# A change to a kernel

A Trainium2 kernel in raw Bass. Each change is traced through the code before it is run; then its result is given, and at the end why.

## The inputs

The reference program's inputs, by name, type and shape:

~~~text
x: float32 [128, 32, 128]
itok_B_0_15: int32 [128]
itok_B_0_8: int32 [128]
L0_cond_weights: float32 [16, 128, 128]
L0_cond_b: float32 [16, 128]
L0_ffn_w_router: float32 [16, 128]
L0_ffn_gate_up_proj: float32 [16, 128, 512]
L0_ffn_down_proj: float32 [16, 256, 128]
L0_ffn_w_gate: float32 [256, 128]
L0_ffn_w_up: float32 [256, 128]
L0_ffn_w_down: float32 [128, 256]
L1_cond_W1: float32 [10, 128, 32]
L1_cond_b1: float32 [10, 32]
L1_cond_W2: float32 [10, 32, 128]
L1_cond_b2: float32 [10, 128]
L1_cond_gamma: float32 [10, 128]
L1_cond_beta: float32 [10, 128]
L1_ffn_router_w: float32 [128, 8]
L1_ffn_w1: float32 [8, 128, 512]
L1_ffn_b1: float32 [8, 512]
L1_ffn_w2: float32 [8, 512, 128]
L1_ffn_b2: float32 [8, 128]
L1_ffn_sw1: float32 [128, 512]
L1_ffn_sb1: float32 [512]
L1_ffn_sw2: float32 [512, 128]
L1_ffn_sb2: float32 [128]
~~~

## The kernel

This version passes the check below. Parts that the changes do not touch are left out, as marked.

~~~python
import concourse.bass as bass
from concourse import mybir
from contextlib import ExitStack
def adaln_moe_two_layers(
    nc: bass.Bass,
    x: bass.AP,
    subj: bass.AP,
    lang: bass.AP,
    c0_w: bass.AP,
    c0_b: bass.AP,
    f0_router: bass.AP,
    f0_gate_up: bass.AP,
    f0_down: bass.AP,
    f0_sh_gate: bass.AP,
    f0_sh_up: bass.AP,
    f0_sh_down: bass.AP,
    c1_w1: bass.AP,
    c1_b1: bass.AP,
    c1_w2: bass.AP,
    c1_b2: bass.AP,
    c1_gamma: bass.AP,
    c1_beta: bass.AP,
# ... lines 23 to 32 left out
):
# ... lines 34 to 37 left out
    ALU = mybir.AluOpType
    ACT = mybir.ActivationFunctionType
    AX = mybir.AxisListType
    ds = bass.ds
    P = 128
    T, H = x.shape
    B = subj.shape[1]
    S = T // B
    NSUB = c0_w.shape[0]
    E0, _, F0x2 = f0_gate_up.shape
    F0 = F0x2 // 2
    C0 = F0 // P
    NLANG = c1_b2.shape[0]
    A = c1_w1.shape[1] // NLANG
    E1, _, F1 = f1_w1.shape
    C1 = F1 // P
    TOP_K = 2
    CAP = min(max(4, -(-TOP_K * 5 * T // (4 * E1))), T)
    SHARED_SCALE = 0.1
    LN_EPS = 1e-5
    BIG = 2.0 ** 120
    TINY = 1.1920929e-07
    NT = T // P
    G = 4
    NG = NT // G
    GB = G * P // S
    GP = G * P
    QB = P // S
    NBLK = NT + E0 - 1
    NBLKP = -(-NBLK // 4) * 4
    U = 2
    UP = U * P
    GPE = CAP // UP
    NQ = E1 * GPE
    ROW = H + 1
    FAR = 65536
    DROP = 16384
    HID = NLANG * A
    NCH = -(-HID // P)
    TAIL = HID - (NCH - 1) * P
    LASTK = TAIL + NLANG
    KROWS = [P] * (NCH - 1) + [LASTK]
    assert CAP % UP == 0 and TAIL % 32 == 0 and NG % 2 == 0 and E1 % 2 == 0 and GPE % 2 == 1
    rows0 = nc.dram_tensor("rows0", (NBLKP * P, ROW), fp32).ap()
    back0 = nc.dram_tensor("back0", (T, H), fp32).ap()
    rows1 = nc.dram_tensor("rows1", (E1 * CAP, ROW), fp32).ap()
    back1 = nc.dram_tensor("back1", (TOP_K * T, H), fp32).ap()
# ... lines 85 to 91 left out
    with ctx:
        def sb(name, shape, dt=fp32):
            return ctx.enter_context(nc.sbuf_tensor(name, shape, dt))
        def sem(name):
            return ctx.enter_context(nc.semaphore(name))
        acc = sb("acc", [P, NT, H])
        featT = sb("featT", [P, T])
        disp = sb("disp", [P, NT, ROW])
        with ExitStack() as layer0:
            def sb0(name, shape, dt=fp32):
                return layer0.enter_context(nc.sbuf_tensor(name, shape, dt))
# ... lines 103 to 105 left out
            with nc.sbuf_tensor("w_raw", [P, E0 * F0x2], fp32) as w_raw:
# ... lines 107 to 115 left out
        NX = GPE
# ... lines 117 to 129 left out
        rt0 = sb("rt0", [P, E0])
        rt1 = sb("rt1", [P, E1])
# ... lines 132 to 138 left out
        sw2 = sb("sw2", [P, C1, H])
        sb1 = sb("sb1", [P, C1])
        sb2 = sb("sb2", [P, H])
        xT = [sb(f"xT{k}", [P, GP]) for k in range(2)]
        act = [sb(f"act{k}", [P, C1, GP]) for k in range(2)]
        sil = sb("sil", [P, C0, GP])
        b1r = [sb(f"b1r{k}", [P, C1]) for k in range(2)]
        b2r = [sb(f"b2r{k}", [P, H]) for k in range(2)]
        blk_x = [sb(f"blk_x{s}", [P, ROW]) for s in range(4)]
        act0, act1 = (a[:, C0:C1, :].rearrange("p c t -> p (c t)") for a in act)
        assert 4 * H + 2 * F0 <= (C1 - C0) * GP
        blk_y = [act0[:, s * H:(s + 1) * H] for s in range(4)]
        blk_i = [sb(f"blk_i{s}", [P, 1], i32) for s in range(8)]
        blk_xh = [sb(f"blk_xh{k}", [P, P], fp32r) for k in range(2)]
        blk_xl = [sb(f"blk_xl{k}", [P, P], fp32r) for k in range(2)]
        blk_s = [act0[:, 4 * H + k * F0:4 * H + (k + 1) * F0] for k in range(2)]
        blk_a = [act1[:, k * F0:(k + 1) * F0] for k in range(2)]
        blk_aT = [act1[:, (2 + k) * F0:(3 + k) * F0] for k in range(2)]
        grp_i = [sb(f"grp_i{k}", [P, U], i32) for k in range(NX)]
        zrow = sb("zrow", [P, 1032])
        ident = sb("ident", [P, P])
# ... lines 160 to 175 left out
        RT = NT // 4
        assert RT % G == 0
        W = NT * E0
        assert W == NT * TOP_K * E1 and W == 512
        lg = sb("lg", [P, W])
# ... lines 181 to 186 left out
        before = sb("before", [P, E1], bf16)
# ... lines 188 to 212 left out
        PS = [ctx.enter_context(nc.psum_tensor(f"PS{i}", [P, 512], fp32)) for i in range(8)]
# ... lines 214 to 216 left out
        ld_tab = sem("ld_tab")
# ... lines 218 to 226 left out
        poolk = sem("poolk")
# ... lines 228 to 232 left out
        pe_xt = sem("pe_xt")
        xT_done = sem("xT_done")
        pe_c = sem("pe_c")
        condA = sem("condA")
        condD = sem("condD")
        pe_ht = sem("pe_ht")
        hT_done = sem("hT_done")
        pe_l = sem("pe_l")
        lg_done = sem("lg_done")
        pe_tok = sem("pe_tok")
        tok_done = sem("tok_done")
        mx0 = sem("mx0")
        sg0 = sem("sg0")
        mk0 = sem("mk0")
        pe_rank0 = sem("pe_rank0")
        slots0 = sem("slots0")
        blocks0 = sem("blocks0")
        scaled = sem("scaled")
        sc0 = sem("sc0")
# ... lines 252 to 277 left out
        b_var = sem("b_var")
        b_std = sem("b_std")
        b_nb = sem("b_nb")
        b_nm = sem("b_nm")
        b_nt = sem("b_nt")
        b_xn = sem("b_xn")
        b_lg = sem("b_lg")
        b_lc = sem("b_lc")
        b_rk = sem("b_rk")
        b_bt = sem("b_bt")
        b_tk = sem("b_tk")
        ex_in = sem("ex_in")
        ex_out = sem("ex_out")
        mk1 = sem("mk1")
        pe_rank1 = sem("pe_rank1")
        slots1 = sem("slots1")
        codes0 = sem("codes0")
        codes1 = sem("codes1")
        sc1 = [[sem(f"sc1_{k}{h}") for h in range(2)] for k in range(2)]
# ... lines 297 to 320 left out
        mm = nc.tensor.matmul
        def at(ap, i):
            return ap[i] if isinstance(i, int) else ap[ds(i, 1)].squeeze(0)
        def residual(ops, eng, n):
            eng.wait_ge(y0_ld[n % 4], 16 * (n // 4 + 1))
            a = acc[:, n * G:(n + 1) * G, :]
            ops.tensor_tensor(a, a, y0g[n % 4][:, :, :], ALU.add).then_inc(x1_done, 1)
        def split_rounds(n):
            return range(max(n - 3, 0) * (E0 // 2) // (NG - 2), max(n - 2, 0) * (E0 // 2) // (NG - 2))
        def tile(buf, i):
            return buf[:, i * P:(i + 1) * P]
        @block.sync
# ... lines 333 to 375 left out
            def load_block(j, s, first=False):
                if not first:
                    sp.wait_ge(e_xt, j - 3)
                    sp.wait_ge(e_ix, j - 3)
                sp.dma_start(blk_x[s][:, :], at(rows0_b, j)).then_inc(bx_ld[s], 16)
# ... lines 381 to 392 left out
            def load_weights(e, k, split=None):
                if split is not None:
                    sp.wait_ge(w_sp, split)
                sp.dma_start(w1r[k][:, :], at(f1_w1, e)).then_inc(w_ld[k], 16)
            def load_rest(e, k, free_at=None):
                if free_at is not None:
                    sp.wait_ge(q_oc, free_at)
                sp.dma_start(w2r[k][:, :, :], at(f1_w2, e).rearrange("(c p) h -> p c h", p=P)).then_inc(wb_ld[k], 16)
                sp.dma_start(b1r[k][:, :], at(f1_b1, e)).then_inc(wb_ld[k], 16)
                sp.dma_start(b2r[k][:, :], f1_b2[ds(e, 1), :].partition_broadcast(P)).then_inc(wb_ld[k], 16)
            def load_group(m, k, first=False):
                if not first:
                    sp.wait_ge(q_xt, m - (NX - 1))
                    sp.wait_ge(q_ix, m - (NX - 1))
                sp.dma_start(grp_x[k][:, :, :], at(rows1_q, m)).then_inc(gx_ld[k], 16)
# ... lines 408 to 437 left out
        def _(pool):
            gp = nc.gpsimd
            gp.memset(ident[:, :], 0.0).then_inc(poolk, 1)
            pool.wait_ge(poolk, 1)
            gp.affine_select(out=ident[:, :], in_=ident[:, :], compare_op=ALU.not_equal, fill=1.0,
                             base=0, pattern=[[-1, P]], channel_multiplier=1).then_inc(poolk, 1)
            gp.memset(zrow[:, :], 0.0).then_inc(poolk, 1)
            gp.memset(tri[:, :], -1.0).then_inc(poolk, 1)
            gp.memset(ones_b[:, :], 1.0).then_inc(poolk, 1)
            gp.memset(rst[:, :], 1.0).then_inc(poolk, 1)
            gp.memset(rst1[:, :], 1.0).then_inc(poolk, 1)
            pool.wait_ge(poolk, 7)
            gp.affine_select(out=tri[:, :], in_=tri[:, :], compare_op=ALU.is_ge, fill=0.0,
                             base=0, pattern=[[-1, P]], channel_multiplier=1).then_inc(poolk, 1)
            gp.memset(rst[:, :].rearrange("p (e i) -> p e i", i=NT)[:, :, 0:1], 0.0).then_inc(poolk, 1)
            gp.memset(rst1[:, :].rearrange("p (e i) -> p e i", i=RT)[:, :, 0:1], 0.0).then_inc(poolk, 1)
            gp.iota(rowI[:, :], pattern=[[1, 1]], base=0, channel_multiplier=1).then_inc(poolk, 1)
            gp.iota(codes[:, :], pattern=[[-P, NT]], base=FAR, channel_multiplier=-1,
                    allow_small_or_imprecise_dtypes=True).then_inc(poolk, 1)
# ... lines 457 to 461 left out
                    allow_small_or_imprecise_dtypes=True).then_inc(poolk, 1)
            gp.iota(colL[:, 0:HID], pattern=[[1, NLANG], [0, A]], base=0, channel_multiplier=0,
                    allow_small_or_imprecise_dtypes=True).then_inc(poolk, 1)
            gp.iota(colL[:, HID:NCH * P], pattern=[[1, NCH * P - HID]], base=0, channel_multiplier=0,
                    allow_small_or_imprecise_dtypes=True).then_inc(poolk, 1)
            gp.memset(ones_f[:, :], 1.0).then_inc(poolk, 1)
            gp.memset(epsc[:, :], LN_EPS).then_inc(poolk, 1)
            pool.wait_ge(poolk, 19)
            gp.tensor_copy(disp[:, :, H:ROW], codes[:, :].unsqueeze(2)).then_inc(codes0, 1)
            for e in range(E0):
                cols = slice(e * F0x2, (e + 1) * F0x2)
                pool.wait_ge(g_hi, e + 1)
                gp.tensor_tensor(w_gul[:, cols], w_raw[:, cols], w_guh[:, cols].bitcast(fp32),
                                 ALU.subtract).then_inc(g_lo, 1)
            pool.wait_ge(zero0, 16 * (NBLKP // 4))
            pool.wait_ge(codes0, 1)
            for t in range(NT):
                if t % (NT // 2) == 0:
                    pool.wait_ge(slots0, t // (NT // 2) + 1)
                if t % G == 0:
                    pool.wait_ge(scaled, t + G)
                gp.indirect_dma_start(rows0, bass.IndirectOffsetOnAxis(ap=slot[:, 0, t:t + 1], axis=0),
                                      disp[:, t, :], None, bounds_check=NBLKP * P - 1,
                                      oob_is_err=False).then_inc(sc0, 16)
            last_token = pool.to_reg(T - 1)
            with pool.Fori(0, NBLKP // 8) as it:
                for c in range(8):
                    s = c % 4
                    pool.wait_ge(e_oc, it * 8 + (c + 1))
                    pool.sem_inc(pool_turn)
                    gp.indirect_dma_start(back0, bass.IndirectOffsetOnAxis(ap=blk_i[c][:, 0:1], axis=0),
                                          blk_y[s][:, :], None, bounds_check=last_token,
                                          oob_is_err=False).then_inc(by_st[s], 16)
            pool.wait_ge(acc0, NG)
            pool.wait_ge(x1_done, 2)
            for n in range(2, NG):
                residual(gp, pool, n)
            pool.wait_ge(zero1, 16 * (E1 * CAP // (4 * P) + TOP_K * T // (8 * P)))
            HT = NT // 2
            for k in range(TOP_K):
                for t in range(NT):
                    if k == 0 and t % RT == 0:
                        pool.wait_ge(slots1, t // RT + 1)
                        pool.wait_ge(b_tk, (t + RT) // G)
                    if k == 1 and t == 0:
                        pool.wait_ge(slots1, NT // RT + 1)
                    gp.indirect_dma_start(rows1, bass.IndirectOffsetOnAxis(ap=slot[:, k, t:t + 1], axis=0),
                                          disp[:, t, :], None, bounds_check=E1 * CAP - 1,
                                          oob_is_err=False).then_inc(sc1[k][t // HT], 16)
                    if (k, t) in ((0, NT - 8), (1, HT - 8)):
                        h = k
                        pool.wait_ge(sc1[0][h], 16 * HT)
                        half = slice(h * HT, (h + 1) * HT)
                        gp.tensor_scalar(disp[:, half, H:ROW], codes[:, half].unsqueeze(2), float(-T), None,
                                         ALU.add).then_inc(codes1, 1)
                        pool.wait_ge(codes1, h + 1)
            last_row = pool.to_reg(TOP_K * T - 1)
            with pool.Fori(0, E1 // 2) as it:
                for v in range(2 * GPE):
                    k = v % 2
                    pool.wait_ge(q_oc, it * (2 * GPE) + (v + 1))
                    pool.sem_inc(pool_turn)
                    for u in range(U):
# ... lines 525 to 528 left out
        def _(eng):
            sc = nc.scalar
            def cp(dst, src):
                return sc.activation(dst, src, ACT.Copy)
            eng.dma_start(c0w[:, :].rearrange("p (s h) -> p s h", s=NSUB),
                          c0_w.rearrange("s p h -> p s h")).then_inc(ld_c0w, 16)
            eng.preload_act_table(ACT.Sigmoid)
            def copy_x(n):
                eng.wait_ge(pe_xt, n + 1)
                cp(xT[n % 2][:, :], PS[0][:, :]).then_inc(xT_done, 1)
            copy_x(0)
            for n in range(NG + 1):
                if n < NG:
                    if n + 1 < NG:
                        copy_x(n + 1)
                    for b in range(2):
                        eng.wait_ge(pe_c, QB * n + b + 1)
                        cp(condS[b * S:(b + 1) * S, :, :],
                           PS[1 + b][0:S, :].rearrange("p (i h) -> p i h", h=H)).then_inc(condA, 1)
                if n >= 1:
                    eng.wait_ge(pe_tok, n)
                    cp(disp[:, (n - 1) * G:n * G, 0:H],
                       PS[7][:, :].rearrange("p (i h) -> p i h", h=H)).then_inc(tok_done, 1)
                    for r in split_rounds(n):
                        eng.wait_ge(g_ld[r], 16)
                        for e in (2 * r, 2 * r + 1):
                            cp(w_guh[:, e * F0x2:(e + 1) * F0x2],
                               w_raw[:, e * F0x2:(e + 1) * F0x2]).then_inc(g_hi, 1)
            eng.wait_ge(mx0, 1)
            sc.activation(score[:, :], m1[:, :], ACT.Sigmoid).then_inc(sg0, 1)
            eng.preload_act_table(ACT.Silu)
            eng.wait_ge(sg0, 1)
            eng.wait_ge(tok_done, NG)
            for n in range(NG):
                for c in range(C0):
                    eng.wait_ge(pe_gu, 2 * C0 * n + 2 * c + 1)
                    if n >= 1:
                        eng.wait_ge(act_done, C0 * (n - 1) + c + 1)
                    sc.activation(sil[:, c, :], PS[2 * c][:, :], ACT.Silu).then_inc(sil_done, 1)
                for t in range(n * 2 * G, min((n + 1) * 2 * G, NT)):
                    sc.activation(disp[:, t, 0:H], disp[:, t, 0:H], ACT.Copy,
                                  scale=score[:, t:t + 1]).then_inc(scaled, 1)
            def copy_xT(j, k):
                eng.wait_ge(e_xt, j + 1)
                cp(blk_xh[k][:, :], PS[5 + k][:, 0:P]).then_inc(e_xc, 1)
            def silu(j, k):
                eng.wait_ge(e_gu, j + 1)
                sc.activation(blk_s[k][:, :], PS[k][:, 0:F0], ACT.Silu).then_inc(e_sl, 1)
            def copy_aT(j, k):
                eng.wait_ge(e_ta, j + 1)
                cp(blk_aT[k][:, :], PS[2 + k][:, 0:F0]).then_inc(e_at, 1)
            def act_stage(j, k, first=False, last=False):
                if not last:
                    copy_xT(j + 1, 1 - k)
                silu(j, k)
                if not first:
                    copy_aT(j - 1, 1 - k)
# ... lines 586 to 590 left out
                    act_stage(it * 4 + (4 + s), s % 2)
            for j in range(NBLKP - 4, NBLKP):
                act_stage(j, j % 2, last=j == NBLKP - 1)
            copy_aT(NBLKP - 1, (NBLKP - 1) % 2)
            eng.wait_ge(ld_l1, 16 * (2 * (NCH - 1) + 8))
            def copy_x1(n):
                eng.wait_ge(b_xt, n + 1)
                cp(xh[n % 2][:, :], PS[0][:, :]).then_inc(b_xc, 1)
            def copy_rows(m):
                eng.wait_ge(b_bt, m + 1)
                cp(disp[:, m * G:(m + 1) * G, 0:H],
                   PS[6][:, :].rearrange("p (i h) -> p i h", h=H)).then_inc(b_tk, 1)
            def shared1_silu(n):
                for c in range(C1):
                    eng.wait_ge(s_gu, C1 * n + c + 1)
                    eng.wait_ge(b_w2, NG)
                    if n >= 2:
                        eng.wait_ge(s_dn, n - 1)
                    sc.activation(act[n % 2][:, c, :], PS[c][:, :], ACT.Silu,
                                  bias=sb1[:, c:c + 1]).then_inc(s_sl, 1)
            copy_x1(0)
            for n in range(NG + 2):
# ... lines 613 to 629 left out
                if 1 <= n < NG + 1:
                    eng.wait_ge(b_nb, n)
                    for i in range(G):
                        ins = sc.activation(nrm[k][:, i, :], nrm[k][:, i, :], ACT.Identity,
                                            scale=rstd[k][:, i:i + 1], bias=nmr[k][:, i:i + 1])
                    ins.then_inc(b_nm, 1)
                if n == NG:
                    eng.preload_act_table(ACT.Silu)
# ... lines 638 to 643 left out
            def q_copy(q, k):
                eng.wait_ge(q_xt, q + 1)
                cp(xh[k][:, 0:UP], PS[0][:, 0:UP]).then_inc(q_xc, 1)
            def q_silu(q, k, e, biases=None):
                if biases is not None:
                    eng.wait_ge(wb_ld[e], biases)
                for c in range(C1):
                    if c % 2 == 0:
                        eng.wait_ge(q_gu, q * (C1 // 2) + (c // 2 + 1))
                    sc.activation(act[k][:, c, 0:UP], PS[1 + k * (C1 // 2) + c // 2][:, (c % 2) * UP:(c % 2 + 1) * UP],
                                  ACT.Silu, bias=b1r[e][:, c:c + 1]).then_inc(q_sl, 1)
            def q_stage(q, b, it48=0, last=False):
                if not last:
                    q_copy(q + 1, (b + 1) % 2)
                q_silu(q, b % 2, b // GPE % 2,
                       it48 + (b // (2 * GPE) + 1) * 48 if b % GPE == 0 else None)
# ... lines 660 to 673 left out
        def _(dve):
            v = nc.vector
            chain = [0]
            def link(ins):
                chain[0] += 1
                ins.then_inc(dch, 1)
                dve.wait_ge(dch, chain[0])
            def bc(ap, shape):
                return ap.to_broadcast(shape)
# ... lines 683 to 689 left out
            link(v.tensor_scalar(other[:, :], colL[:, :], rowF[0:NLANG, :], -BIG, ALU.not_equal, ALU.mult))
            dve.wait_ge(ld_tab, 16 * 7)
            link(v.tensor_scalar(hot0[:, :], subjI[:, :], rowF[0:NSUB, :], None, ALU.is_equal))
            link(v.tensor_scalar(hot1[:, :], langI[:, :], rowF[0:NLANG, :], None, ALU.is_equal))
            link(v.tensor_copy(hot1b[:, :], hot1[:, :]))
            v.engine_nop().then_inc(dve_ready, 1)
            def first_max(vals, ne, keys, out, i0, n):
                shape = [P, n, ne]
                w3 = lambda a: a[:, i0 * ne:(i0 + n) * ne].rearrange("p (i e) -> p i e", e=ne)
                top, best = m1[:, i0:i0 + n], m3[:, i0:i0 + n]
                link(v.tensor_reduce(top, w3(vals), AX.X, ALU.max))
                link(v.tensor_tensor(w3(keys), w3(vals), bc(top.unsqueeze(2), shape), ALU.is_equal))
                link(v.tensor_tensor(w3(keys), w3(keys), bc(revE[:, E0 - ne:E0].unsqueeze(1), shape), ALU.mult))
                link(v.tensor_reduce(best, w3(keys), AX.X, ALU.max))
                link(v.tensor_tensor(out, w3(keys), bc(best.unsqueeze(2), shape), ALU.is_equal))
# ... lines 705 to 707 left out
            for n in range(NG + 1):
# ... lines 709 to 719 left out
                                      PS[1 + b][0:S, :].rearrange("p (i h) -> p i h", h=H)).then_inc(condD, 1)
                if n == 0:
                    dve.wait_ge(pe_tab, 1)
                    link(v.tensor_copy(c0bT[:, :], PS[6][:, 0:B]))
                    link(v.tensor_copy(gamT[:, :], PS[6][:, B:2 * B]))
                    link(v.tensor_copy(betT[:, :], PS[6][:, 2 * B:3 * B]))
                    v.engine_nop().then_inc(tab_done, 1)
                if n >= 1:
                    dve.wait_ge(pe_l, n)
                    v.tensor_copy(lg[:, m * G * E0:n * G * E0], PS[6][:, 0:G * E0]).then_inc(lg_done, 1)
                    if n * G % RT == 0:
                        dve.wait_ge(lg_done, n)
                        first_max(lg, E0, t1, by_t(mask[:, :], NT)[:, n * G - RT:n * G, :], n * G - RT, RT)
            def glu0(n):
                for c in range(C0):
                    dve.wait_ge(sil_done, C0 * n + c + 1)
                    dve.wait_ge(pe_gu, 2 * C0 * n + 2 * c + 2)
                    if n >= 2:
                        dve.wait_ge(pe_dn, n - 1)
                    v.tensor_tensor(act[n % 2][:, c, :], PS[2 * c + 1][:, :], sil[:, c, :],
                                    ALU.mult).then_inc(act_done, 1)
            def add0(n):
                dve.wait_ge(pe_dn, n + 1)
                a = acc[:, n * G:(n + 1) * G, :]
                v.tensor_tensor(a, a, PS[4][:, :].rearrange("p (i h) -> p i h", h=H), ALU.add).then_inc(acc0, 1)
# ... lines 745 to 756 left out
            HN = NT // 2
# ... lines 758 to 776 left out
            def index(c, turn):
                dve.wait_ge(bx_ld[c % 4], turn * 32 + (c // 4 + 1) * 16)
                v.tensor_scalar(blk_i[c][:, :], blk_x[c % 4][:, H:ROW], -1.0, float(FAR), ALU.mult,
                                ALU.add).then_inc(e_ix, 1)
            def low(j, k):
                dve.wait_ge(e_xc, j + 1)
                v.tensor_tensor(blk_xl[k][:, :], PS[5 + k][:, 0:P], blk_xh[k][:, :].bitcast(fp32),
                                ALU.subtract).then_inc(e_xl, 1)
            def glu(j, k):
                dve.wait_ge(e_sl, j + 1)
                v.tensor_tensor(blk_a[k][:, :], PS[k][:, F0:F0x2], blk_s[k][:, :], ALU.mult).then_inc(e_ac, 1)
            def result(j, s, stored=None):
                dve.wait_ge(e_dn, j + 1)
                if stored is not None:
                    dve.wait_ge(by_st[s], stored)
                v.tensor_copy(blk_y[s][:, :], PS[4 if s % 2 == 0 else 7][:, 0:H]).then_inc(e_oc, 1)
            def dve_stage(j, c, turn=0, stored=None):
                if not (isinstance(j, int) and j + 1 == NBLKP):
                    low(j + 1, (c + 1) % 2)
                index(c, turn)
                glu(j, c % 2)
                if not (isinstance(j, int) and j < 2):
                    result(j - 2, (c - 2) % 4, stored)
# ... lines 800 to 810 left out
            WE = NT * E1
            L3 = [P, NT, E1]
            def choice_slots(k, i0, n, pos):
                cols = slice(k * WE + i0 * E1, k * WE + (i0 + n) * E1)
                link(v.scalar_tensor_tensor(out=keep[:, cols], in0=pos, scalar=float(CAP), in1=mask[:, cols],
                                            op0=ALU.is_lt, op1=ALU.mult))
                link(v.tensor_tensor(et(t3[:, cols], n), et(pos, n), bc(baseE[:, :].unsqueeze(2), [P, E1, n]),
                                     ALU.add))
                if k == 0:
                    v.engine_nop().then_inc(b_rk, 1)
                link(v.tensor_tensor(t3[:, cols], t3[:, cols], keep[:, cols], ALU.mult))
                link(v.tensor_reduce(slotF[:, k, i0:i0 + n], by_t(t3[:, cols], n), AX.X, ALU.add))
                v.tensor_scalar(slot[:, k, i0:i0 + n], slotF[:, k, i0:i0 + n], float(DROP), None,
                                ALU.add).then_inc(slots1, 1)
            def first_choices(r):
                cols = slice(r * RT * E1, (r + 1) * RT * E1)
                first_max(lg, E1, t2, by_t(mask[:, cols], RT), r * RT, RT)
                link(v.tensor_tensor_scan(seen[:, cols], rst1[:, :], mask[:, cols], 0.0, ALU.mult, ALU.add))
                v.engine_nop().then_inc(mk1, 1)
            def first_slots(r):
                dve.wait_ge(pe_rank1, r + 1)
                last = et(seen[:, r * RT * E1:(r + 1) * RT * E1], RT)[:, :, RT - 1]
                if r == 0:
                    link(v.tensor_copy(before[:, :], last))
                else:
                    link(v.tensor_tensor(before[:, :], before[:, :], last, ALU.add))
                choice_slots(0, r * RT, RT, PS[7][:, WE:WE + RT * E1])
            def x1_low(n):
                dve.wait_ge(b_xc, n + 1)
                if n >= 2:
                    dve.wait_ge(b_w1, NCH * (n - 1))
                v.tensor_tensor(xl[n % 2][:, :], PS[0][:, :], xh[n % 2][:, :].bitcast(fp32),
                                ALU.subtract).then_inc(b_xl, 1)
            dve.wait_ge(ld_l1, 16 * (2 * (NCH - 1) + 8))
            link(v.tensor_copy(a_w1h[:, :], a_w1[:, :]))
            v.tensor_tensor(a_w1l[:, :], a_w1[:, :], a_w1h[:, :].bitcast(fp32), ALU.subtract).then_inc(b_ws, 1)
            link(v.tensor_copy(sw1h[:, :], sw1[:, :]))
            v.tensor_tensor(sw1l[:, :], sw1[:, :], sw1h[:, :].bitcast(fp32), ALU.subtract).then_inc(b_ws, 1)
            def split_features(n):
                dve.wait_ge(b_w1, NCH * min(NG - 1 + n, NG))
                if n >= 2:
                    dve.wait_ge(s_gu, C1 * (n - 1))
                f = featT[:, n * GP:(n + 1) * GP]
                link(v.tensor_copy(xh[n % 2][:, :], f))
                v.tensor_tensor(xl[n % 2][:, :], f, xh[n % 2][:, :].bitcast(fp32), ALU.subtract).then_inc(s_sp, 1)
# ... lines 856 to 858 left out
            for n in range(NG + 3):
# ... lines 860 to 865 left out
                if 1 <= n < NG + 1:
# ... lines 867 to 877 left out
                    for i in range(G):
                        ins = v.bn_aggr(mv[:, i, :], bn6[:, i, :])
                    ins.then_inc(b_var, 1)
                if 2 <= n < NG + 2:
                    g = n - 2
# ... lines 883 to 887 left out
                                    ALU.add).then_inc(b_xn, 1)
                if 1 <= n < NG + 1:
                    dve.wait_ge(b_std, n)
                    link(v.reciprocal(rstd[k][:, :], rstd[k][:, :]))
                    v.scalar_tensor_tensor(out=nmr[k][:, :], in0=mv[:, :, 0], scalar=-1.0, in1=rstd[k][:, :],
                                           op0=ALU.mult, op1=ALU.mult).then_inc(b_nb, 1)
                if n >= 3:
                    m = n - 3
                    dve.wait_ge(b_lg, m + 1)
                    v.tensor_copy(lg[:, m * G * E1:(m + 1) * G * E1], PS[7][:, 0:G * E1]).then_inc(b_lc, 1)
                    if (m + 1) * G % RT == 0:
                        dve.wait_ge(b_lc, m + 1)
                        first_choices((m + 1) * G // RT - 1)
            def add1(n):
                dve.wait_ge(s_dn, n + 1)
                a = acc[:, n * G:(n + 1) * G, :]
                link(v.scalar_tensor_tensor(out=a, in0=PS[4][:, :].rearrange("p (i h) -> p i h", h=H),
                                            scalar=SHARED_SCALE, in1=a, op0=ALU.mult, op1=ALU.add))
                v.tensor_tensor(a, a, bc(sb2[:, :].unsqueeze(1), [P, G, H]), ALU.add).then_inc(s_ac, 1)
# ... lines 907 to 943 left out
            def q_index(k, turn):
                dve.wait_ge(gx_ld[k], turn * 16 + 16)
                v.tensor_scalar(grp_i[k][:, :], grp_x[k][:, :, H], -1.0, float(FAR), ALU.mult,
                                ALU.add).then_inc(q_ix, 1)
            def q_low(q, k):
                dve.wait_ge(q_xc, q + 1)
                v.tensor_tensor(xl[k][:, 0:UP], PS[0][:, 0:UP], xh[k][:, 0:UP].bitcast(fp32),
                                ALU.subtract).then_inc(q_xl, 1)
            def split_weights(k, loaded, e2):
                dve.wait_ge(w_ld[k], loaded)
                v.tensor_copy(w1h[k][:, :], w1r[k][:, :]).then_inc(w_sp, 1)
                dve.wait_ge(w_sp, e2 + 1)
                v.tensor_tensor(w1l[k][:, :], w1r[k][:, :], w1h[k][:, :].bitcast(fp32), ALU.subtract).then_inc(w_sp, 1)
            def q_result(q, k, e, turn=None):
                dve.wait_ge(q_dn, q + 1)
                if turn is not None:
                    dve.wait_ge(gy_st[k], turn * (16 * U))
                v.tensor_tensor(grp_y[k][:, :, :], PS[5 + k][:, 0:UP].rearrange("p (u h) -> p u h", h=H),
                                bc(b2r[e][:, :].unsqueeze(1), [P, U, H]), ALU.add).then_inc(q_oc, 1)
            def q_stage(q, b, it2=0, itg=0, it4=0, it16=0):
                if not (isinstance(q, int) and q + 2 >= NQ):
                    q_index((b + 2) % NX, it2 + (b + 2) // NX)
                    q_low(q + 2, b % 2)
                q_result(q, b % 2, b // GPE % 2, itg + b // 2 if b >= 2 else None)
                if b % (2 * GPE) == 1:
                    split_weights(1, it16 + 16 * (b // (2 * GPE) + 1), it4 + (b // (2 * GPE) * 4 + 2))
                if b % (2 * GPE) == GPE + 1 and not (isinstance(q, int) and q + GPE >= NQ):
                    split_weights(0, it16 + 16 * (b // (2 * GPE) + 2), it4 + (b // (2 * GPE) * 4 + 4))
# ... lines 972 to 995 left out
        def _(pe):
            def tr(dst, src, k=P):
                return nc.tensor.transpose(dst, src, ident[0:k, 0:k])
            def x_in(n):
                pe.wait_ge(x_ld[n], 16)
                if n >= 1:
                    pe.wait_ge(xT_done, n)
                for i in range(G):
                    last = tr(tile(PS[0], i), acc[:, n * G + i, :])
                last.then_inc(pe_xt, 1)
            def keep_busy(bank, n):
                for _ in range(n):
                    mm(bank[:, :], ident[:, :], zrow[:, 0:512], start=True, stop=True)
# ... lines 1009 to 1012 left out
            for n in range(NG + 1):
# ... lines 1014 to 1040 left out
                if n == 0:
                    pe.wait_ge(dve_ready, 2)
                    pe.wait_ge(ld_tab, 16 * 7)
                    mm(PS[6][:, 0:B], c0bs[:, :], hot0[:, :], start=True, stop=True)
                    mm(PS[6][:, B:2 * B], gam[:, :], hot1[:, :], start=True, stop=True)
                    mm(PS[6][:, 2 * B:3 * B], bet[:, :], hot1[:, :], start=True, stop=True).then_inc(pe_tab, 1)
                if n >= 1:
                    m = n - 1
                    pe.wait_ge(hT_done, n)
                    if m >= 1:
                        pe.wait_ge(lg_done, m)
                        pe.wait_ge(tok_done, m)
                    for i in range(G):
                        last = mm(PS[6][:, i * E0:(i + 1) * E0], tile(featT, m * G + i), rt0[:, :],
                                  start=True, stop=True)
                    last.then_inc(pe_l, 1)
                    for i in range(G):
                        last = tr(tile(PS[7], i), tile(featT, m * G + i))
                    last.then_inc(pe_tok, 1)
            def shared0_up(n):
                for c in range(C0):
                    for w, b in ((shg, 2 * c), (shu, 2 * c + 1)):
                        if n >= 1:
                            pe.wait_ge(act_done, C0 * (n - 1) + c + 1)
                        mm(PS[b][:, :], w[:, c * P:(c + 1) * P], featT[:, n * GP:(n + 1) * GP],
                           start=True, stop=True).then_inc(pe_gu, 1)
            def shared0_down(n):
                pe.wait_ge(act_done, C0 * (n + 1))
                if n >= 1:
                    pe.wait_ge(acc0, n)
                for i in range(G):
                    for c in range(C0):
                        last = mm(tile(PS[4], i), tile(act[n % 2][:, c, :], i), shd[:, c, :],
                                  start=c == 0, stop=c == C0 - 1)
                last.then_inc(pe_dn, 1)
            pe.wait_ge(ld_sh0, 48)
            shared0_up(0)
            pe.wait_ge(mk0, 1)
            pe.wait_ge(poolk, 19)
            mm(PS[6][:, 0:E0], ones_b[:, :], seen[:, :].rearrange("p (e i) -> p e i", i=NT)[:, :, NT - 1],
               start=True, stop=True).then_inc(pe_rank0, 1)
            mm(PS[5][:, :], tri[:, :], mask[:, :], start=True, stop=False)
            mm(PS[5][:, :], ones_b[:, :], seen[:, :], start=False, stop=True).then_inc(pe_rank0, 1)
            for n in range(1, NG):
                shared0_up(n)
                shared0_down(n - 1)
            shared0_down(NG - 1)
            def x_tr(j, s, turn, k):
                pe.wait_ge(bx_ld[s], turn * 16 + 16)
                tr(PS[5 + k][:, 0:P], blk_x[s][:, 0:H]).then_inc(e_xt, 1)
            def gate_up(j, k, off):
                pe.wait_ge(e_xl, j + 1)
                high, low = (w[:, ds(off, F0x2)] for w in (w_guh, w_gul))
                mm(PS[k][:, :], blk_xh[k][:, :], high, start=True, stop=False)
                mm(PS[k][:, :], blk_xh[k][:, :], low, start=False, stop=False)
                mm(PS[k][:, :], blk_xl[k][:, :], high, start=False, stop=True).then_inc(e_gu, 1)
            def a_tr(j, k):
                pe.wait_ge(e_ac, j + 1)
                for c in range(C0):
                    last = tr(tile(PS[2 + k], c), tile(blk_a[k], c))
                last.then_inc(e_ta, 1)
            def down(j, k, off, first=False):
                pe.wait_ge(e_at, j + 1)
                if not first:
                    pe.wait_ge(e_oc, j - 1)
                for c in range(C0):
                    last = mm(PS[4 if k == 0 else 7][:, 0:H], blk_aT[k][:, c * P:(c + 1) * P],
                              w_dn[:, ds(off + c * H, H)], start=c == 0, stop=c == C0 - 1)
                last.then_inc(e_dn, 1)
            def offsets(j, n):
                _, vals = nc.values_load_multi_w_load_instructions(
                    w_at[0:1, ds(j, n), :].rearrange("o j k -> o (j k)"), engines=(mybir.EngineType.PE,), min_val=0,
                    max_val=(E0 - 1) * max(F0x2, C0 * H),
                    skip_runtime_bounds_check_because="a count of at most E0 - 1, times the stride")
                return vals[0::2], [nc.s_assert_within(
                    v, 0, (E0 - 1) * C0 * H, skip_runtime_bounds_check_because="the down weights' stride")
                    for v in vals[1::2]]
            pe.wait_ge(acc0, NG)
            pe.wait_ge(blocks0, 1)
            pe.wait_ge(slots0, 2)
            pe.wait_ge(tok_done, NG)
            pe.wait_ge(g_lo, E0)
            pe.wait_ge(ld_dn, 16)
            def pe_stages(j0, turn, offs_g, offs_d):
                for i in range(len(offs_g)):
                    j = j0 + i
                    static = isinstance(j, int)
                    if not (static and j == NBLKP - 1):
                        x_tr(j + 1, (i + 1) % 4, turn + (i + 1) // 4, (i + 1) % 2)
                    gate_up(j, i % 2, offs_g[i])
                    if not (static and j < 2):
                        down(j - 2, i % 2, offs_d[i], first=static and j < 4)
                    if not (static and j < 1):
                        a_tr(j - 1, (i + 1) % 2)
# ... lines 1135 to 1145 left out
            def x1_in(n):
                pe.wait_ge(x1_done, n + 1)
                if n >= 1:
                    pe.wait_ge(b_xl, n)
                for i in range(G):
                    last = tr(tile(PS[0], i), acc[:, n * G + i, :])
                last.then_inc(b_xt, 1)
            WE = NT * E1
            def rank1(r):
                cols = slice(r * RT * E1, (r + 1) * RT * E1)
                pos = PS[7][:, WE:WE + RT * E1]
                pe.wait_ge(mk1, r + 1)
                pe.wait_ge(b_lc, (r + 1) * RT // G)
                mm(pos, tri[:, :], mask[:, cols], start=True, stop=False)
                last = mm(pos, ones_b[:, :], seen[:, cols], start=False, stop=r == 0)
                if r:
                    last = mm(pos.rearrange("p (e i) -> p e i", i=RT), ones_b[:, :],
                              before[:, :].unsqueeze(2).to_broadcast([P, E1, RT]), start=False, stop=True)
                last.then_inc(pe_rank1, 1)
            def shared1_up(n, chunks=range(C1)):
                pe.wait_ge(s_sp, n + 1)
                for c in chunks:
                    if n >= 1:
                        pe.wait_ge(s_sl, C1 * (n - 1) + c + 1)
                    high, low = sw1h[:, c * P:(c + 1) * P], sw1l[:, c * P:(c + 1) * P]
                    mm(PS[c][:, :], high, xh[n % 2][:, :], start=True, stop=False)
                    mm(PS[c][:, :], high, xl[n % 2][:, :], start=False, stop=False)
                    mm(PS[c][:, :], low, xh[n % 2][:, :], start=False, stop=True).then_inc(s_gu, 1)
# ... lines 1174 to 1176 left out
            for n in range(NG + 3):
# ... lines 1178 to 1220 left out
                    last.then_inc(b_nt, 1)
                if n >= 3:
                    m = n - 3
                    pe.wait_ge(b_xn, m + 1)
                    if m >= 1:
                        pe.wait_ge(b_lc, m)
                        if m * G >= RT:
                            pe.wait_ge(b_rk, m * G // RT)
                        pe.wait_ge(b_tk, m)
                    for i in range(G):
                        last = mm(PS[7][:, i * E1:(i + 1) * E1], tile(featT, m * G + i), rt1[:, :],
                                  start=True, stop=True)
                    last.then_inc(b_lg, 1)
                    for i in range(G):
                        last = tr(tile(PS[6], i), tile(featT, m * G + i))
                    last.then_inc(b_bt, 1)
            def shared1_down(n):
                pe.wait_ge(s_sl, C1 * (n + 1))
                if n >= 1:
                    pe.wait_ge(s_ac, n)
                for i in range(G):
                    for c in range(C1):
                        last = mm(tile(PS[4], i), tile(act[n % 2][:, c, :], i), sw2[:, c, :],
                                  start=c == 0, stop=c == C1 - 1)
                last.then_inc(s_dn, 1)
# ... lines 1246 to 1248 left out
            shared1_up(2, range(C1 // 2))
            pe.wait_ge(b_tk, NG)
            pe.wait_ge(mk1, NT // RT + 1)
            mm(PS[6][:, 0:E1], ones_b[:, :], before[:, :], start=True, stop=True)
            mm(PS[5][:, 0:WE], tri[:, :], mask[:, WE:2 * WE], start=True, stop=False)
            mm(PS[5][:, 0:WE], ones_b[:, :], seen[:, WE:2 * WE], start=False, stop=True).then_inc(pe_rank1, 1)
            shared1_up(2, range(C1 // 2, C1))
            shared1_down(1)
# ... lines 1257 to 1259 left out
            def q_tr(k, turn):
                pe.wait_ge(gx_ld[k], turn * 16 + 16)
                for u in range(U):
                    last = tr(tile(PS[0], u), grp_x[k][:, u, 0:H])
                last.then_inc(q_xt, 1)
            def q_up(q, k, e):
                for c in range(C1):
                    y = PS[1 + k * (C1 // 2) + c // 2][:, (c % 2) * UP:(c % 2 + 1) * UP]
                    high, low = (w[e][:, c * P:(c + 1) * P] for w in (w1h, w1l))
                    mm(y, high, xh[k][:, 0:UP], start=True, stop=False)
                    mm(y, high, xl[k][:, 0:UP], start=False, stop=False)
                    last = mm(y, low, xh[k][:, 0:UP], start=False, stop=True)
                    if c % 2 == 1:
                        last.then_inc(q_gu, 1)
            def q_down(q, k, e, first=False):
                pe.wait_ge(q_sl, q * C1 + C1)
                if not first:
                    pe.wait_ge(q_oc, q - 1)
                for u in range(U):
                    for c in range(C1):
                        last = mm(PS[5 + k][:, u * P:(u + 1) * P], act[k][:, c, u * P:(u + 1) * P],
                                  w2r[e][:, c, :], start=c == 0, stop=c == C1 - 1)
                last.then_inc(q_dn, 1)
            def q_stage(q, w, e, we, k, turn, weights=None, first=False, last=False):
                pe.wait_ge(q_xl, q + 1)
                if not last:
                    q_tr(k, turn)
                if weights is not None:
                    pe.wait_ge(w_sp, weights)
                q_up(q, w, e)
                if not (isinstance(q, int) and q == 0):
                    q_down(q - 1, 1 - w, we, first=first)
            def q_args(b, it2=0, it4=0):
                return (b % 2, b // GPE % 2, (b - 1) // GPE % 2, (b + 1) % NX, it2 + (b + 1) // NX,
                        it4 + 2 * (b // GPE + 1) if b % GPE == 0 else None)
# ... lines 1295 to 1307 left out
def kernel(**inputs):
# ... lines 1309 to 1348 left out
    args = [nc.dram_tensor(f"in_{k}", a.shape, mybir.dt.from_np(a.dtype), kind="ExternalInput").ap()
            for k, a in arrays.items()]
    res = nc.dram_tensor("out_x", (nb * ns, h), mybir.dt.float32, kind="ExternalOutput").ap()
# ... lines 1352 to 1355 left out
~~~

## The check

Each version is built for the chip and then run in the instruction-level simulator with its race detector on. The run must end, and the outputs must be finite and agree with the reference within bounds. A version can fail by a data race, a semaphore race, a deadlock, NaN or inf, wrong values, a read of memory that it has not written, or a refusal by the build. The simulator fills memory that was never written with NaN and refuses most reads of bytes that still belong to an earlier tile. The race detector takes semaphore waits and drains, with what follows from them, as order. Queue order serves between TensorE's matmuls and transposes, except in the row-tile case below; on another engine it does not order a compute instruction's write after an earlier compute instruction's read, whatever the distance. It also counts as data races, when nothing orders them, two engines on one PSUM bank and 32-partition quadrant, reads included; two matmuls from different row tiles of one tiling mode into one bank and quadrant; and two Pool instructions in which different Q7 cores both read or both write the same 16 partitions, the cores being counted from each operand's start partition. A wait on an engine's compute instruction covers its earlier compute instructions. Most reads of SBUF or PSUM bytes last written under another tensor's name are refused, padding included.

## Change 1, to the kernel above

~~~diff
--- before.py
+++ after.py
@@ -145,6 +145,8 @@
         b1r = [sb(f"b1r{k}", [P, C1]) for k in range(2)]
         b2r = [sb(f"b2r{k}", [P, H]) for k in range(2)]
         blk_x = [sb(f"blk_x{s}", [P, ROW]) for s in range(4)]
+        idr0 = sil[:, 0, 0:P + E0]
+        idr1 = sil[:, 1, 0:P + E1]
         act0, act1 = (a[:, C0:C1, :].rearrange("p c t -> p (c t)") for a in act)
         assert 4 * H + 2 * F0 <= (C1 - C0) * GP
         blk_y = [act0[:, s * H:(s + 1) * H] for s in range(4)]
@@ -239,7 +241,7 @@
         hT_done = sem("hT_done")
         pe_l = sem("pe_l")
         lg_done = sem("lg_done")
-        pe_tok = sem("pe_tok")
+        idr_ready = sem("idr_ready")
         tok_done = sem("tok_done")
         mx0 = sem("mx0")
         sg0 = sem("sg0")
@@ -284,7 +286,6 @@
         b_lg = sem("b_lg")
         b_lc = sem("b_lc")
         b_rk = sem("b_rk")
-        b_bt = sem("b_bt")
         b_tk = sem("b_tk")
         ex_in = sem("ex_in")
         ex_out = sem("ex_out")
@@ -468,6 +469,9 @@
             gp.memset(epsc[:, :], LN_EPS).then_inc(poolk, 1)
             pool.wait_ge(poolk, 19)
             gp.tensor_copy(disp[:, :, H:ROW], codes[:, :].unsqueeze(2)).then_inc(codes0, 1)
+            pool.wait_ge(ld_tab, 16 * 7)
+            gp.tensor_copy(idr0[:, 0:P], ident[:, :])
+            gp.tensor_copy(idr0[:, P:P + E0], rt0[:, :]).then_inc(idr_ready, 1)
             for e in range(E0):
                 cols = slice(e * F0x2, (e + 1) * F0x2)
                 pool.wait_ge(g_hi, e + 1)
@@ -493,6 +497,8 @@
                                           blk_y[s][:, :], None, bounds_check=last_token,
                                           oob_is_err=False).then_inc(by_st[s], 16)
             pool.wait_ge(acc0, NG)
+            gp.tensor_copy(idr1[:, 0:P], ident[:, :])
+            gp.tensor_copy(idr1[:, P:P + E1], rt1[:, :]).then_inc(idr_ready, 1)
             pool.wait_ge(x1_done, 2)
             for n in range(2, NG):
                 residual(gp, pool, n)
@@ -546,9 +552,11 @@
                         cp(condS[b * S:(b + 1) * S, :, :],
                            PS[1 + b][0:S, :].rearrange("p (i h) -> p i h", h=H)).then_inc(condA, 1)
                 if n >= 1:
-                    eng.wait_ge(pe_tok, n)
-                    cp(disp[:, (n - 1) * G:n * G, 0:H],
-                       PS[7][:, :].rearrange("p (i h) -> p i h", h=H)).then_inc(tok_done, 1)
+                    eng.wait_ge(lg_done, n)
+                    for j in range(2):
+                        ins = cp(disp[:, (n - 1) * G + 2 * j:(n - 1) * G + 2 * j + 2, 0:H],
+                                 PS[6 + j][:, 0:2 * (P + E0)].rearrange("p (i c) -> p i c", c=P + E0)[:, :, 0:P])
+                    ins.then_inc(tok_done, 1)
                     for r in split_rounds(n):
                         eng.wait_ge(g_ld[r], 16)
                         for e in (2 * r, 2 * r + 1):
@@ -597,9 +605,11 @@
                 eng.wait_ge(b_xt, n + 1)
                 cp(xh[n % 2][:, :], PS[0][:, :]).then_inc(b_xc, 1)
             def copy_rows(m):
-                eng.wait_ge(b_bt, m + 1)
-                cp(disp[:, m * G:(m + 1) * G, 0:H],
-                   PS[6][:, :].rearrange("p (i h) -> p i h", h=H)).then_inc(b_tk, 1)
+                eng.wait_ge(b_lc, m + 1)
+                for j in range(2):
+                    ins = cp(disp[:, m * G + 2 * j:m * G + 2 * j + 2, 0:H],
+                             PS[6 + j][:, 0:2 * (P + E1)].rearrange("p (i c) -> p i c", c=P + E1)[:, :, 0:P])
+                ins.then_inc(b_tk, 1)
             def shared1_silu(n):
                 for c in range(C1):
                     eng.wait_ge(s_gu, C1 * n + c + 1)
@@ -726,7 +736,11 @@
                     v.engine_nop().then_inc(tab_done, 1)
                 if n >= 1:
                     dve.wait_ge(pe_l, n)
-                    v.tensor_copy(lg[:, m * G * E0:n * G * E0], PS[6][:, 0:G * E0]).then_inc(lg_done, 1)
+                    for j in range(2):
+                        ins = v.tensor_copy(
+                            lg[:, (m * G + 2 * j) * E0:(m * G + 2 * j + 2) * E0].rearrange("p (i e) -> p i e", e=E0),
+                            PS[6 + j][:, 0:2 * (P + E0)].rearrange("p (i c) -> p i c", c=P + E0)[:, :, P:P + E0])
+                    ins.then_inc(lg_done, 1)
                     if n * G % RT == 0:
                         dve.wait_ge(lg_done, n)
                         first_max(lg, E0, t1, by_t(mask[:, :], NT)[:, n * G - RT:n * G, :], n * G - RT, RT)
@@ -834,7 +848,7 @@
                     link(v.tensor_copy(before[:, :], last))
                 else:
                     link(v.tensor_tensor(before[:, :], before[:, :], last, ALU.add))
-                choice_slots(0, r * RT, RT, PS[7][:, WE:WE + RT * E1])
+                choice_slots(0, r * RT, RT, PS[7][:, 3 * P:3 * P + RT * E1])
             def x1_low(n):
                 dve.wait_ge(b_xc, n + 1)
                 if n >= 2:
@@ -894,7 +908,11 @@
                 if n >= 3:
                     m = n - 3
                     dve.wait_ge(b_lg, m + 1)
-                    v.tensor_copy(lg[:, m * G * E1:(m + 1) * G * E1], PS[7][:, 0:G * E1]).then_inc(b_lc, 1)
+                    for j in range(2):
+                        ins = v.tensor_copy(
+                            lg[:, (m * G + 2 * j) * E1:(m * G + 2 * j + 2) * E1].rearrange("p (i e) -> p i e", e=E1),
+                            PS[6 + j][:, 0:2 * (P + E1)].rearrange("p (i c) -> p i c", c=P + E1)[:, :, P:P + E1])
+                    ins.then_inc(b_lc, 1)
                     if (m + 1) * G % RT == 0:
                         dve.wait_ge(b_lc, m + 1)
                         first_choices((m + 1) * G // RT - 1)
@@ -1050,13 +1068,12 @@
                     if m >= 1:
                         pe.wait_ge(lg_done, m)
                         pe.wait_ge(tok_done, m)
+                    if m == 0:
+                        pe.wait_ge(idr_ready, 1)
                     for i in range(G):
-                        last = mm(PS[6][:, i * E0:(i + 1) * E0], tile(featT, m * G + i), rt0[:, :],
-                                  start=True, stop=True)
+                        last = mm(PS[6 + i // 2][:, (i % 2) * (P + E0):(i % 2 + 1) * (P + E0)],
+                                  tile(featT, m * G + i), idr0, start=True, stop=True)
                     last.then_inc(pe_l, 1)
-                    for i in range(G):
-                        last = tr(tile(PS[7], i), tile(featT, m * G + i))
-                    last.then_inc(pe_tok, 1)
             def shared0_up(n):
                 for c in range(C0):
                     for w, b in ((shg, 2 * c), (shu, 2 * c + 1)):
@@ -1153,9 +1170,9 @@
             WE = NT * E1
             def rank1(r):
                 cols = slice(r * RT * E1, (r + 1) * RT * E1)
-                pos = PS[7][:, WE:WE + RT * E1]
+                pos = PS[7][:, 3 * P:3 * P + RT * E1]
                 pe.wait_ge(mk1, r + 1)
-                pe.wait_ge(b_lc, (r + 1) * RT // G)
+                pe.wait_ge(b_tk, (r + 1) * RT // G)
                 mm(pos, tri[:, :], mask[:, cols], start=True, stop=False)
                 last = mm(pos, ones_b[:, :], seen[:, cols], start=False, stop=r == 0)
                 if r:
@@ -1227,13 +1244,12 @@
                         if m * G >= RT:
                             pe.wait_ge(b_rk, m * G // RT)
                         pe.wait_ge(b_tk, m)
+                    if m == 0:
+                        pe.wait_ge(idr_ready, 2)
                     for i in range(G):
-                        last = mm(PS[7][:, i * E1:(i + 1) * E1], tile(featT, m * G + i), rt1[:, :],
-                                  start=True, stop=True)
+                        last = mm(PS[6 + i // 2][:, (i % 2) * (P + E1):(i % 2 + 1) * (P + E1)],
+                                  tile(featT, m * G + i), idr1, start=True, stop=True)
                     last.then_inc(b_lg, 1)
-                    for i in range(G):
-                        last = tr(tile(PS[6], i), tile(featT, m * G + i))
-                    last.then_inc(b_bt, 1)
             def shared1_down(n):
                 pe.wait_ge(s_sl, C1 * (n + 1))
                 if n >= 1:
~~~

### Trace

1. Hunks in order.
- `idr0 = sil[:, 0, 0:P + E0]` and `idr1 = sil[:, 1, 0:P + E1]` are new views of `sil`.
- `pe_tok` is replaced by `idr_ready`; `b_bt` is dropped.
- Pool waits `ld_tab` 112, then copies `ident` and `rt0` into `idr0`. After `acc0` it copies `ident` and `rt1` into `idr1`.
- ACT's layer 0 row copy waits `lg_done` and reads banks 6 and 7 in two pieces.
- `copy_rows` waits `b_lc` and likewise reads banks 6 and 7.
- DVE's logit copies for both layers read banks 6 and 7, columns P onward of each block.
- `choice_slots` and `rank1` move the ranks to `PS[7][:, 3 * P:...]`; `rank1` waits `b_tk` instead of `b_lc`.
- PE's logit matmuls and transposes become one matmul per tile against `idr0` or `idr1`, two tiles per bank.

2. Do the shapes fit? `W == NT * E0 == 512` and `W == NT * TOP_K * E1` give E0 = 2·E1. `RT % G == 0` makes NT a multiple of 16, so E0 is at most 32. A bank then holds at most 2·(128+32) = 320 of 512 columns. `RT * E1` is NT·E1/4 = 256/4 = 64, so the ranks occupy columns 384 to 447, while layer 1 blocks end at or below 2·(128+16) = 288. They fit without overlap. The old start WE = 256 would have overlapped, which explains the move.

3. Is the arithmetic still right? A matmul gives `lhsT.T @ rhs`, so a `featT` tile against [ident | rt] yields the token rows followed by their logits. Each matmul has `start=True` and completes its group alone. Clearing the bank's bits at the second block leaves the first block's data in place, as the Trainium skill's PSUM page states that only bits are cleared.

4. Who writes `idr0` before PE reads it? Pool has passed `poolk` 19, so `ident` is complete. It waits `ld_tab` 112. The load of `rt0` is left out, so its semaphore is not shown. Both copies precede the `idr_ready` increment, and a wait on the second covers the first. PE waits `idr_ready` 1 at m = 0. All copies start at partition 0, so each Q7 core keeps its own partitions.

5. Is `sil` overwritten too early? ACT's first Silu follows `eng.wait_ge(tok_done, NG)`. That count follows `lg_done` NG, hence `pe_l` NG, hence every matmul on `idr0`. For `idr1`, Pool waits `acc0` NG: `add0(NG-1)` waits `pe_dn` NG, whose matmuls wait `act_done` C0·NG, by which every `glu0` has read `sil`. PE waits `idr_ready` 2. `C0` must be at least 2 for index 1; PS[4] is the down bank and PS[2c+1] the up banks, consistent with C0 = 2. The aliasing holds on the printed lines.

6. Layer 0 loop, banks 6 and 7. Trip n = 1 (m = 0): PE writes both banks and increments `pe_l` to 1; DVE reads both and sets `lg_done` 1; ACT waits `lg_done` 1, reads both and sets `tok_done` 1. Trip n = 2: PE waits `lg_done` 1 and `tok_done` 1 before writing. A middle trip repeats this with m. At n = NG, PE waits only for `tok_done` NG-1, then writes; ACT's reads of that last group end at `tok_done` NG. Inside the loop the three engines alternate cleanly.

7. Who next touches bank 6 after the last trip? PE runs `shared0_up(0)`, which has no `act_done` wait at n = 0 and uses banks 0 to 3. It then runs `pe.wait_ge(mk0, 1)`, `pe.wait_ge(poolk, 19)` and `mm(PS[6][:, 0:E0], ones_b[:, :], seen...)`. Is ACT's final `cp(... PS[6 + j][:, 0:2 * (P + E0)] ...)` finished by then? Before the change ACT read PS[7] here, and bank 6 had only DVE as a reader, so a signal from DVE covered it. Now ACT reads bank 6 after `lg_done` NG.

8. Does `mk0` imply `tok_done` NG? `mk0` announces `mask` and `seen`; DVE makes these from `first_max`, which waits only `lg_done` NG. That same value releases ACT's reads, so the two run side by side. The line that raises `mk0` is left out (745 to 756). An order through ACT would need DVE to wait for `sil_done` or `sg0` before it; nothing in the printed mask work needs either. The `poolk` wait concerns early constants only. The printed `pe.wait_ge(tok_done, NG)` comes later, after all of `shared0_down`, before the block phase.

9. The consequence is a PE write against an ACT read of bank 6, all quadrants, and of the same columns 0 to E0-1. The PSUM page says TensorE write against ScalarE read on one bank and quadrant raises a collision, and the stated check counts it as a data race. DVE's longer chain may in practice finish after ACT, but elapsed time gives no order to the detector.

10. Layer 1, for comparison. `rank1(r)` waits `b_tk`, so ACT has finished bank 7; DVE reads the ranks after `pe_rank1`; the next logit matmul waits `b_rk`. The final `mm(PS[6][:, 0:E1], ...)` follows `pe.wait_ge(b_tk, NG)`, which covers ACT's reads of bank 6. Here the corresponding edge exists.

11. Does the stronger `rank1` wait risk a cycle? `b_tk` comes from `copy_rows`, which needs only `b_lc` from DVE. The calls' places in the ACT and PE loops are left out, so a stall there can be neither shown nor excluded.

12. Weighing: shapes, the `sil` aliasing and the layer 1 guards hold. The exposed place is the layer 0 rank matmul into bank 6, released by a DVE signal that does not cover ACT's new reads. Unless the unseen `mk0` line follows ACT work, the forecast is a data race on PSUM, met before layer 1 starts.

Verdict before the run: it fails with a data race (chance of passing: 13 in 100).

### Result

The version failed with a data race.

~~~text
PsumBankConflict: PSUM bank conflict (core 0): PE WRITE(PS6) and the earlier Activation READ(PS6) both use PSUM bank 6, partitions 0-31, and nothing orders them: the earlier instruction is Activation instruction #52 and engine PE is only synchronized with Activation instructions through #49.
Prior Instruction I-1036 : ACT Activation wait:S[lg_done]>=8 out=[dt.float32@disp_set+3612:[[4128, 128], [129, 2], [1, 128]]] in=[dt.float32@PS6_set:[[512, 128], [144, 2], [1, 128]], 0, 1, 0] func=ActivationFunctionType.Copy 
Current Instruction I-4183 :  PE Matmult wait:S[poolk]>=19 out=[dt.float32@PS6_set:[[512, 128], [1, 16]]] in=[dt.bfloat16@seen_set+31:[[512, 128], [32, 16]], dt.bfloat16@ones_b_set:[[128, 128], [1, 128]]] start_tensor_calc=True stop_tensor_calc=True tile_size=(128, 128) tile_position=(0, 0)  update:S[pe_rank0]++1
~~~

## Trying a fix

Step 8 found it. `Activation READ(PS6)`, instruction #52, waits `lg_done` 8 and fills `disp` from offset 3612, tile 28: the j = 0 copy at n = NG. PE's rank matmul is synchronized only through #49. The repair can supply `tok_done` NG before that write.

~~~diff
--- before.py
+++ after.py
@@ -1094,4 +1094,5 @@
             shared0_up(0)
             pe.wait_ge(mk0, 1)
+            pe.wait_ge(tok_done, NG)
             pe.wait_ge(poolk, 19)
             mm(PS[6][:, 0:E0], ones_b[:, :], seen[:, :].rearrange("p (e i) -> p e i", i=NT)[:, :, NT - 1],
~~~

`tok_done` NG is raised by the last j = 1 copy and also covers #52, so the write to bank 6 is ordered. That copy needs only `lg_done` NG and work queued before it, not the rank matmul, so a new cycle is unlikely. The greater risk is layer 1, now reached: `copy_rows` waits `b_lc`, and its unseen place in the ACT loop may hold back `b_std`, which DVE needs first. A pass is somewhat more likely. Chance of passing: 64 in 100.

The patched version passed the check.

The run confirms that the added wait orders the write after ACT's read and that neither layer then stalls; the patched version was not run on a chip. The patch cures the fault and keeps the whole change. It also holds the `PS[5]` rank matmuls behind the same wait, though ACT's row copies read no part of that bank. The forecast's remark on `b_std` was a guess at left-out lines.

## Why change 1 failed

In the passing kernel ACT copied token rows from `PS[7]`. Bank 6 held logits that DVE alone read in this loop, so a DVE signal sufficed.

The deciding rule is the check's, one bank and quadrant for two engines, and the Trainium skill's PSUM page has it too: an overlap raises `PSUM_COLLISION` and corrupts reads. A chip is harmed only if PE's write meets ACT's read or comes before it; that was not run there.

The trace in hindsight. The forecast was right, by the real cause; steps 7 and 8 decided it. Step 8 names too few ACT signals, since a DVE wait on `tok_done` NG would give the order as well; its conclusion stands. Recounted with E0 = 16, NT = 32, E1 = 8: layer 0 blocks end at 288 of 512 columns and layer 1 blocks at 272, within the bounds 320 and 288 of step 2; ranks sit at 384 to 447. Step 8 rested on the left-out line that raises `mk0`; the message settles that. Steps 4 and 11 left the `rt0` load and a possible stall open; the patched version closes both for the simulator. The runs showed no second fault.

To carry over. When a change gives a PSUM bank a new reader on another engine, recheck every access by the other engines to that bank and quadrant, reads included, also outside the loop: a semaphore from the old reader covers the new one only where something orders its increment after the new read.
